# A change to a kernel

A Trainium2 kernel in raw Bass. Each change is traced through the code before it is run; then its result is given, and at the end why.

## The inputs

From the reference program:

~~~python
kernel_name = 'mk_adaln_d2_jaxref_r8_3477c4'
~~~

The reference program's inputs, by name, type and shape:

~~~text
L0_attn_x: float32 [8, 512, 128]
L0_attn_Wq: float32 [128, 128]
L0_attn_bq: float32 [128]
L0_attn_Wk: float32 [128, 128]
L0_attn_bk: float32 [128]
L0_attn_Wv: float32 [128, 128]
L0_attn_bv: float32 [128]
L0_attn_Wo: float32 [128, 128]
L0_attn_bo: float32 [128]
L0_attn_conv_w: float32 [8, 1, 3]
L0_attn_conv_b: float32 [8]
L0_ffn_g1: float32 [128]
L0_ffn_be1: float32 [128]
L0_ffn_mix_w: float32 [128, 128]
L0_ffn_mix_b: float32 [128]
L0_ffn_g2: float32 [128]
L0_ffn_be2: float32 [128]
L0_ffn_router_w: float32 [128, 8]
L0_ffn_w1: float32 [8, 128, 512]
L0_ffn_b1: float32 [8, 512]
L0_ffn_w2: float32 [8, 512, 128]
L0_ffn_b2: float32 [8, 128]
L0_c: float32 [8, 128]
L0_wmod: float32 [128, 768]
L1_attn_in_proj_w: float32 [512, 128]
L1_attn_conv_w: float32 [256, 1, 4]
L1_attn_conv_b: float32 [256]
L1_attn_x_proj_w: float32 [288, 256]
L1_attn_dt_proj_w: float32 [256, 256]
L1_attn_dt_proj_b: float32 [256]
L1_attn_A_log: float32 [256, 16]
L1_attn_D: float32 [256]
L1_attn_out_proj_w: float32 [128, 256]
L1_ffn_router_w: float32 [128, 8]
L1_ffn_router_b: float32 [8]
L1_ffn_w_c_fc: float32 [8, 128, 512]
L1_ffn_b_c_fc: float32 [8, 1, 512]
L1_ffn_w_gate: float32 [8, 128, 512]
L1_ffn_b_gate: float32 [8, 1, 512]
L1_ffn_w_c_proj: float32 [8, 512, 128]
L1_ffn_b_c_proj: float32 [8, 1, 128]
L1_c: float32 [8, 128]
L1_wmod: float32 [128, 768]
~~~

## The kernel

This version passes the check below. Parts that the changes do not touch are left out, as marked.

~~~python
from contextlib import ExitStack
import numpy as np
# ... lines 3 to 9 stand in the diff
P = 128
NT = S // P
HEADS, HD = 8, 16
TOPK = int(S * 0.2)
SCALE = 0.25 * 1.25
W_LO, W_HI = 25.0, 31.0
E, F = 8, 512
FC = F // P
# ... lines 18 to 23 stand in the diff
K_PART = (0, 1, 2, 0, 1, 2, 0, 1)
LOG1P = (0.99999999, -0.49999893, 0.3332971, -0.24951616, 0.19663274, -0.15269667, 0.10543624, -0.05637361,
         0.01954253, -0.00317606)
TILES = NT * HEADS
# ... lines 28 to 35 left out
FULL = (TOPK + 7) // 8
class Signal:
    def __init__(self, sem, per=1, unit=1):
        self.sem, self.per, self.unit, self.n = sem, per, unit, 0
    def up(self, ins):
        ins.then_inc(self.sem, self.unit)
        self.n += 1
        return ins
    def at(self, b, i=0):
        assert b * self.per + i >= 0
        return self.sem, (b * self.per + i + 1) * self.unit
    def all(self, b):
        return self.at(b, self.per - 1)
# ... lines 49 to 51 left out
    def up(self, ins):
        ins.then_inc(self.sem, 1)
        self.n += 1
        return self.n
    def settle(self):
        self.eng.wait_ge(self.sem, self.n)
# ... lines 58 to 60 left out
def emit(nc, ctx, A, out):
    sb = lambda name, shape, dt=F32: ctx.enter_context(nc.sbuf_tensor(name, shape, dt))
    ps = lambda name, shape, dt=F32: ctx.enter_context(nc.psum_tensor(name, shape, dt))
    pe, act, dve, pool, sp = nc.tensor, nc.scalar, nc.vector, nc.gpsimd, nc.sync
    sem = lambda name: ctx.enter_context(nc.semaphore("s_" + name))
    sig = lambda name, per=1, unit=1: Signal(sem(name), per, unit)
    od, oa = Own(dve, sem("dve")), Own(act, sem("act"))
    s_rare = sem("rare")
    ident = sb("ident", [P, P]); ones_block = sb("ones_block", [P, P])
    onehot = sb("onehot", [3 * 32, 32, P], BF16)
    stacker = sb("stacker", [E, 3 * 32])
    fold = sb("fold", [P, 32])
    zero_bf = sb("zero_bf", [P, S], BF16)
    iota_rev = sb("iota_rev", [P, NT, E])
# ... lines 75 to 80 stand in the diff
             ("cT", [P, 2, B]), ("A_log", [P, DC, NS]))
    LATER = (("mix_w", [P, P]), ("g1", [P, 1]), ("be1", [P, 1]), ("g2", [P, 1]), ("be2", [P, 1]), ("mix_b", [P, 1]),
             ("router0", [P, E]), ("router1", [P, E]), ("router1_b", [P, E]), ("b1T", [P, E * FC]), ("bfcT", [P, E * FC]),
             ("bgT", [P, E * FC]), ("b2", [E, D]), ("bproj", [E, D]), ("in_projT", [P, 2 * DI]), ("m_cw", [P, DC, 4]),
             ("m_cb", [P, DC]), ("m_D", [P, DC]), ("x_projT", [P, DC, DI + 6 * NS]), ("dt_projT", [P, DC, DI]),
# ... lines 86 to 96 stand in the diff
    W1, W2 = WF, WP
    upw = [sig(f"upw{s}", 12, 16) for s in range(2)]
    downw = [sig(f"downw{s}", 8, 16) for s in range(2)]
    def up_at(b, layer, e):
        return upw[e % 2].at(b, (e // 2, 4 + 2 * (e // 2) + 1)[layer])
    def down_at(b, layer, e):
        return downw[e % 2].at(b, 4 * layer + e // 2)
    def sp_up_weights(m):
        layer, e = m // E % 2, m % E
        if m >= 2 * E * B:
            return
        for t, name in (((W1, "w1"),), ((WF, "wfc"), (WG, "wgate")))[layer]:
            upw[e % 2].up(sp.dma_start(t[e % 2][:], A[name][e]))
    def sp_down_weights(m):
        layer, e = m // E % 2, m % E
        if m >= 2 * E * B:
            return
        downw[e % 2].up(sp.dma_start(WP[e % 2][:], A[("w2", "wproj")[layer]][e]))
# ... lines 115 to 126 left out
    att, rest = Space("att", 1), Space("rest", 5)
    in_tiles = lambda t: t[:].rearrange("p (a b) -> p a b", b=P)
    xr = [sb(f"xr{i}", [P, NT, D]) for i in range(3)]
# ... lines 130 to 132 left out
    QT = sb("QT", [P, S]); KT = sb("KT", [P, S])
# ... lines 134 to 160 left out
    below, masked, weighed, gathered = sig("below", TILES), sig("masked", TILES), sig("weighed", TILES), sig("gathered", TILES)
    summed, folded, keyed = sig("summed", GROUPS), sig("folded", GROUPS), sig("keyed", GROUPS)
    pooled, pool_ps, padded = sig("pooled"), sig("pool_ps"), sig("padded")
    scored, emph, expd = sig("scored", TILES), sig("emph", TILES), sig("expd", TILES)
    pturned, carried, mixed = sig("pturned", TILES), sig("carried", TILES), sig("mixed", TILES)
    shared, shareT, chosen, divided = sig("shared", NT), sig("shareT", NT), sig("chosen", NT), sig("divided", NT)
    proj_ps, projected, outT, attended = sig("proj_ps"), sig("projected"), sig("outT"), sig("attended")
# ... lines 168 to 206 stand in the diff
        loaded.up(sp.dma_start(wmod, A["wmod"].rearrange("l p n -> p l n")))
        xin.up(sp.dma_start(xr[0][:], A["x"][0].rearrange("(j p) d -> p j d", p=P)))
        for n, _ in LATER:
            late.up(sp.dma_start(wts[n][:], A[n]))
# ... lines 211 to 216 stand in the diff
                                    pattern=[[-1, P]], channel_multiplier=1))
        built.up(pool.memset(halfs[:], -0.5))
        built.up(pool.memset(ones_block[:], 1.0 / (S * W_LO))); pool.wait_ge(*built.at(0, 3))
        ob = ones_block[:].rearrange("p (g d) -> p g d", d=HD)
        built.up(pool.affine_select(out=ob, in_=ob, compare_op=ALU.is_ge, fill=0.0, base=0,
                                    pattern=[[-HD, HEADS], [0, HD]], channel_multiplier=1)); pool.wait_ge(*built.at(0, 4))
        built.up(pool.affine_select(out=ob, in_=ob, compare_op=ALU.is_ge, fill=0.0, base=HD - 1,
                                    pattern=[[HD, HEADS], [0, HD]], channel_multiplier=-1))
        built.up(pool.memset(zero_bf[:], 0.0))
        built.up(pool.memset(ones_col[:], 1.0))
        built.up(pool.memset(minus_big[:], 0.0)); pool.wait_ge(*built.at(0, 8))
        built.up(pool.affine_select(out=minus_big[:], in_=minus_big[:], compare_op=ALU.not_equal, fill=-BIG, base=0,
                                    pattern=[[-1, P]], channel_multiplier=1))
        built.up(pool.memset(fold[:], 0.0)); pool.wait_ge(*built.at(0, 10))
        ff = fold[:].rearrange("p (h d) -> p h d", d=HD)
        for a in range(3):
            built.up(pool.affine_select(out=ff, in_=ff, compare_op=ALU.not_equal, fill=1.0, base=-HD * a,
# ... lines 234 to 239 stand in the diff
        for a in range(3):
            hot.up(pool.affine_select(out=onehot[:], in_=onehot[:], compare_op=ALU.not_equal, fill=1.0, base=-32 * a,
                                      pattern=[[-1, 32], [0, P]], channel_multiplier=1)); pool.wait_ge(*hot.at(0, 2 + 2 * a))
            hot.up(pool.affine_select(out=stacker[:], in_=stacker[:], compare_op=ALU.not_equal, fill=1.0, base=32 * a,
                                      pattern=[[-1, 96]], channel_multiplier=1)); pool.wait_ge(*hot.at(0, 3 + 2 * a))
    def act_setup():
        act.wait_ge(*loaded.all(0))
        siluc.up(act.activation(wts["cT"][:], wts["cT"][:], ACT.Silu))
        siluc.up(act.activation(Aneg[:], wts["A_log"][:], ACT.Exp))
    def pe_setup():
        pe.wait_ge(*loaded.all(0))
        pe.wait_ge(*siluc.at(0, 0))
        for l in range(2):
            for j in range(6):
                mm = pe.matmul(att.bank[l][:, j * B:(j + 1) * B], wmod[:, l, j * P:(j + 1) * P], wts["cT"][:, l, :], start=True, stop=True)
            modp.up(mm)
        bop.up(pe.matmul(att.bank[3][:, 0:1], wts["Wo"][:], wts["bv"][:], start=True, stop=True))
    def dve_setup():
        for n in range(8 * FULL):
# ... lines 259 to 264 stand in the diff
        ready.up(dve.tensor_scalar(Aneg[:], Aneg[:], -1.0, None, ALU.mult))
        ready.up(dve.tensor_scalar(wts["bq"][:], wts["bq"][:], SCALE, None, ALU.mult))
        for l in range(2):
            dve.wait_ge(*modp.at(0, l))
            od.up(dve.tensor_copy(modT[l][:], att.bank[l][:, 0:6 * B].rearrange("p (j b) -> p b j", b=B))); od.settle()
            for j in (1, 4):
                od.up(dve.tensor_scalar(modT[l][:, :, j:j + 1], modT[l][:, :, j:j + 1], 1.0, None, ALU.add))
            od.settle()
            od.up(dve.tensor_scalar(sgn[:], modT[l][:], 0.0, 2.0, ALU.is_ge, ALU.mult)); od.settle()
            od.up(dve.tensor_scalar(sgn[:], sgn[:], 1.0, None, ALU.subtract)); od.settle()
            od.up(dve.tensor_tensor(stA[:], modT[l][:], sgn[:], ALU.mult)); od.settle()
            od.up(dve.tensor_scalar(stA[:], stA[:], 0.25, None, ALU.max)); od.settle()
            od.up(dve.tensor_tensor(modT[l][:, :, 2:3], stA[:, :, 2:3], sgn[:, :, 2:3], ALU.mult))
            ready.up(dve.tensor_tensor(modT[l][:, :, 5:6], stA[:, :, 5:6], sgn[:, :, 5:6], ALU.mult))
            od.settle()
# ... lines 280 to 285 stand in the diff
        eng.wait_ge(*ready.all(0))
        eng.wait_ge(*loaded.all(0))
    def pe_norm(w, b, k):
        yield 1.0
        yield 1.0
        for j in range(NT):
            pe.wait_ge(*w.normal.at(b, k * NT + j))
            mm = pe.transpose(in_tiles(w.bank[0])[:, j, :], w.nrm[:, j, :], ident[:])
# ... lines 294 to 297 left out
    def act_norm(w, b, k, scale, shift, dst):
        yield 1.0
        yield 1.0
        yield 1.0
        yield 1.0
        act.wait_ge(*w.turned.at(b, k))
        w.normed.up(act.activation(dst[:], w.bank[0][:], ACT.Identity, bias=shift, scale=scale))
        yield 2.0
# ... lines 306 to 335 left out
    def sp_stack(b, half):
        sp.wait_ge(*splitted.at(b, half))
        if b or half:
            sp.wait_ge(*stacked.at(b, 6 * half - 1))
# ... lines 340 to 343 left out
        sp.wait_ge(*bounced.at(b, 6 * half + 5))
        if half:
            sp.wait_ge(*below.all(b))
        elif b:
            sp.wait_ge(*scored.all(b - 1))
        for n, dst, order in ((0, ks, K_PART), (1, qs, Q_PART)):
# ... lines 350 to 356 left out
    def pe_prepare(b):
        bk = att.bank
# ... lines 359 to 362 left out
        for j in range(NT):
            mm = pe.matmul(bk[2][:, j * P:(j + 1) * P], att.hT[:, j * P:(j + 1) * P], wts["Wv"][:], start=True, stop=True)
# ... lines 365 to 368 left out
        for j in range(NT):
            mm = pe.transpose(in_tiles(bk[0])[:, j, :], in_tiles(att.c[1])[:, j, :], ident[:])
# ... lines 371 to 374 left out
        for j in range(NT):
            mm = pe.matmul(bk[3][:, 0:P], att.nrm[:, j, :], att.nrm[:, j, :], start=j == 0, stop=j == NT - 1)
        gram_ps.up(mm)
        pe.wait_ge(*qt.at(b))
        for j in range(NT):
            mm = pe.transpose(in_tiles(bk[0])[:, j, :], QT[:, j * P:(j + 1) * P], ident[:])
# ... lines 381 to 396 left out
        for _ in pe_refill(b, 0):
            yield 0.6
    def act_prepare(b):
        bk, mod = att.bank, modT[0][:, b]
# ... lines 401 to 424 left out
        for _ in act_refill(b, 0):
            yield 0.6
    def dve_prepare(b):
        bk, (c0, c1, c2) = att.bank, att.c
# ... lines 429 to 481 left out
        for _ in range(2 * GT):
# ... lines 483 to 485 left out
        for cost in (2.0, 1.0, 1.0, 2.0, 1.0, 1.0, 1.0, 1.0, 1.0, 2.0, 2.0, 1.0, 4.0, 9.0):
            yield cost
        for _ in range(2 * GT):
            yield 0.6
    def sp_prepare(b):
        for cost in (1.0, 1.0, 1.0, 1.0, 2.0, 2.0, 1.0, 1.0, 2.0, 1.0, 1.0, 1.0, 1.0, 1.0, 2.0, 2.0, 1.0):
            yield cost
        yield from sp_stack(b, 0)
        for _ in range(2 * GT):
# ... lines 495 to 535 left out
        for _ in between:
# ... lines 537 to 556 left out
        for _ in between:
# ... lines 558 to 648 left out
        for _ in between:
# ... lines 650 to 659 left out
        for _ in between:
# ... lines 661 to 706 left out
        sl, fl, few = slice(lo, hi), flagf[:, g], flag[:, g]
# ... lines 708 to 774 left out
        for _ in between:
# ... lines 776 to 781 left out
        for _ in between:
# ... lines 783 to 792 left out
        for _ in between:
# ... lines 794 to 799 left out
        for _ in between:
# ... lines 801 to 804 left out
        for cost in (1.0, 1.0, 1.0, 1.0, 4.0, 9.0):
# ... lines 806 to 810 left out
        for cost in (1.0, 1.0, 1.0, 4.0, 9.0):
# ... lines 812 to 833 left out
    def sp_rescale(b):
        if b + 1 < B:
            if b >= 2:
                sp.wait_ge(*sent.at(b - 2))
            xin.up(sp.dma_start(xr[(b + 1) % 3][:], A["x"][b + 1].rearrange("(j p) d -> p j d", p=P)))
        for _ in range(4):
# ... lines 840 to 928 left out
    def pe_project(b):
        bk = att.bank
        pe.wait_ge(*divided.all(b))
# ... lines 932 to 960 left out
    def pe_add(b, n):
        pe.wait_ge(*out0.at(b, n))
        turned_back.up(pe_turn(in_tiles(rest.c[0]), rest.bank[1]))
        yield 1.0
        yield 2.0
    def dve_add(b, n):
        yield 1.0
        dve.wait_ge(*turned_back.at(b, 2 + n))
        added.up(dve.tensor_tensor(xr[b % 3][:], xr[b % 3][:], in_tiles(rest.bank[1]), ALU.add))
        yield 2.0
    def idle_add():
        yield 1.0
        yield 2.0
    def dve_split_stacked(src, last):
        od.up(dve.tensor_copy(cpart[:], src)); od.settle()
        od.up(dve.tensor_tensor(cres[:], src, cpart[:], ALU.subtract)); od.settle()
        od.up(dve.tensor_copy(cmid[:], cres[:])); od.settle()
        od.up(dve.tensor_copy(cpart[32:64], cmid[32:64]))
        last.up(dve.tensor_tensor(cpart[64:96], cres[64:96], cmid[64:96], ALU.subtract))
    def pe_spread(e, bank):
        return pe.matmul(bank[:], onehot[:, e, :], cpart[:], start=True, stop=True)
    def pe_close(bank):
        return pe.matmul(bank[:], zero_bf[:, 0:P], zero_bf[:], start=False, stop=True)
    def bcast(v):
        return v[:].rearrange("p (j a) -> p j a", a=1).broadcast_to([P, NT, E])
    def dve_first_max(src, oh, vmax, scratch):
        od.up(dve.tensor_reduce(vmax[:], src[:], AX.X, ALU.max)); od.settle()
        od.up(dve.tensor_tensor(scratch[:], src[:], bcast(vmax), ALU.is_equal)); od.settle()
        od.up(dve.tensor_tensor(scratch[:], scratch[:], iota_rev[:], ALU.mult)); od.settle()
        od.up(dve.tensor_reduce(sv["m"][:], scratch[:], AX.X, ALU.max)); od.settle()
        od.up(dve.tensor_tensor(oh[:], scratch[:], bcast(sv["m"]), ALU.is_equal)); od.settle()
# ... lines 992 to 996 left out
    def pe_mixture0(b):
        bk, (c0, c1, c2) = rest.bank, rest.c
# ... lines 999 to 1013 left out
        for _ in range(5):
            yield 1.0
        pe.wait_ge(*chosenT.at(b))
# ... lines 1017 to 1020 left out
        pe.wait_ge(*ct_ready.at(b))
# ... lines 1022 to 1027 left out
        mod = modT[0][:, b]
# ... lines 1029 to 1039 left out
        for _ in range(5):
            yield 1.0
        yield 2.0
    def dve_mixture0(b):
        bk, (c0, c1, c2) = rest.bank, rest.c
# ... lines 1045 to 1047 left out
        dve.wait_ge(*turned_back.at(b, 0))
# ... lines 1049 to 1055 left out
        dve.wait_ge(*turned_back.at(b, 1))
# ... lines 1057 to 1069 left out
        od.up(dve.tensor_tensor(sm["lg"][:], sm["p"][:], sm["oh1"][:], ALU.subtract)); od.settle()
# ... lines 1071 to 1075 left out
        dve.wait_ge(*chosenT_ps.at(b))
        ct_ready.up(dve.tensor_copy(CT, bk[1][0:E]))
        yield 1.0
        dve.wait_ge(*stack_ps.at(b, 0))
# ... lines 1080 to 1085 left out
        for _ in range(3):
            yield 1.0
        yield from pool_norm(rest, b, 2)
        for _ in range(7):
            yield 1.0
        yield 2.0
    def pe_experts0(b):
        bk, n_all = rest.bank, E * FC
        pe.wait_ge(*stacks.at(b, 0))
        spread0.up(pe_spread(0, bk[2]))
        yield 1.0
        for n in range(n_all + 3):
            if n >= 3:
                e, c = (n - 3) // FC, (n - 3) % FC
                pe.wait_ge(*weighed0.at(b, n - 3))
                if c == 0:
                    pe.wait_ge(*down_at(b, 0, e))
# ... lines 1103 to 1118 left out
        bk, n_all = rest.bank, E * FC
# ... lines 1120 to 1138 left out
    def dve_experts0(b):
# ... lines 1140 to 1144 left out
        dve.wait_ge(*y0.at(b))
# ... lines 1146 to 1149 left out
        n_all = E * FC
# ... lines 1151 to 1163 left out
    def sp_experts0(b):
        yield 1.0
        for n in range(E * FC + 3):
            if n >= 3 and (n - 3) % FC == FC - 1:
                sp.wait_ge(*down0.at(b, n - 3))
                sp_down_weights(2 * E * b + (n - 3) // FC + 2)
            if n % FC == 0 and 0 < n:
                sp.wait_ge(*up0.at(b, n - 1))
# ... lines 1172 to 1175 left out
    def pe_mamba(b):
        bk = rest.bank
# ... lines 1178 to 1188 left out
        for m in range(DC):
            pe.wait_ge(*xed.at(b, DC - 1))
            if m == 0:
                pe.wait_ge(*split_in.all(b))
# ... lines 1193 to 1201 left out
        pe.wait_ge(*dins.all(b))
        for m in range(DC):
            for k in range(DC):
                mm = pe.matmul(bk[m][:], wts["dt_projT"][:, k, m * P:(m + 1) * P], din[k], start=k == 0, stop=k == DC - 1)
            dt_ps.up(mm)
            yield 1.0
        pe.wait_ge(*stacks.at(b, 1))
        pe.matmul(bk[2][:], zero_bf[:, 0:P], zero_bf[:], start=True, stop=False)
        for _ in range(3 + len(LOG1P) - 1):
# ... lines 1211 to 1213 left out
        bk = rest.bank
# ... lines 1215 to 1235 left out
        for _ in range(DC + 1):
# ... lines 1237 to 1239 left out
        softe.up(act.activation(e, e, ACT.Exp, scale=-1.0))
        for _ in range(2 + len(LOG1P) - 1):
            yield 1.0
        yield 2.0
    def dve_mamba(b):
        bk, c2 = rest.bank, rest.c[2]
        c = ((rest.c[0], rest.c[1]), (rest.c[2], cbs[0]))
        dve.wait_ge(*added.at(b, 0))
# ... lines 1248 to 1264 left out
        dve.wait_ge(*stack_ps.at(b, 1))
# ... lines 1266 to 1287 left out
        for _ in range(2 * DC + 2 * DC):
# ... lines 1289 to 1294 left out
        for _ in range(DC):
# ... lines 1296 to 1298 left out
        for _ in range(3 + len(LOG1P) - 1):
# ... lines 1300 to 1302 left out
    def pe_states(b):
        bk = rest.bank
# ... lines 1305 to 1326 left out
        for k in range(DC):
            yield 1.0
            pe.wait_ge(*yzd.at(b, k))
            mm = pe.matmul(bk[0][:], wts["out_projT"][:, k, :], yz[k], start=k == 0, stop=k == DC - 1)
# ... lines 1331 to 1335 left out
        bk = rest.bank
# ... lines 1337 to 1370 left out
    def dve_states(b):
        bk, (c0, c1, c2) = rest.bank, rest.c
# ... lines 1373 to 1393 left out
        for k in range(DC):
# ... lines 1395 to 1397 left out
            else:
                dve.wait_ge(*addedY.all(b))
# ... lines 1400 to 1405 left out
    def pool_states(b):
# ... lines 1407 to 1428 left out
        for _ in range(DC + 2):
            yield 1.0
        yield from idle_add()
    def pe_mixture1(b):
        bk = rest.bank
        yield from pe_norm(rest, b, 4)
        pe.wait_ge(*rest.normed.at(b, 4))
# ... lines 1436 to 1721 stand in the diff
            costs = [next(e, None) for e in engines]
            assert len(set(costs)) == 1, costs
            if costs[0] is None:
                return
            yield costs[0]
    def prepare(b):
        yield from lockstep(pe_prepare(b), act_prepare(b), dve_prepare(b), pool_prepare(b), sp_prepare(b))
    def attend(b):
# ... lines 1730 to 1732 left out
        yield from lockstep(pe_project(b), act_project(b), dve_project(b))
    def att_turn(b):
        yield from attend(b)
        if b + 1 < B:
            yield from prepare(b + 1)
    def the_rest(b):
        yield from lockstep(pe_mixture0(b), act_mixture0(b), dve_mixture0(b), pool_mixture0(b))
# ... lines 1740 to 1746 stand in the diff
        while first or second:
            if second is None or (first is not None and done_first / first_work <= done_second / second_work):
                cost = next(first, None)
                first, done_first = (first, done_first + cost) if cost is not None else (None, done_first)
            else:
                cost = next(second, None)
# ... lines 1753 to 1755 left out
    for eng in (pe, act, dve, pool, sp):
        started(eng)
    for _ in prepare(0):
        pass
    pool_one_hots()
# ... lines 1761 to 1766 stand in the diff
        together(att_turn(b + 1), ATT_WORK, the_rest(b), REST_WORK)
    for _ in the_rest(B - 1):
        pass
    sp.wait_ge(*sent.at(B - 1))
# ... lines 1771 to 1811 left out
~~~

## The check

Each version is built for the chip and then run in the instruction-level simulator with its race detector on. The run must end, and the outputs must be finite and agree with the reference within bounds. A version can fail by a data race, a semaphore race, a deadlock, NaN or inf, wrong values, a read of memory that it has not written, or a refusal by the build. The simulator fills memory that was never written with NaN and refuses most reads of bytes that still belong to an earlier tile.

## Change 1, to the kernel above

~~~diff
--- before.py
+++ after.py
@@ -3,7 +3,7 @@
 import concourse.bass as bass
 from concourse import mybir
 from concourse.alu_op_type import AluOpType as ALU
-F32, BF16, F16, I32 = mybir.dt.float32, mybir.dt.bfloat16, mybir.dt.float16, mybir.dt.int32
+F32, BF16, F16, I32, U32 = mybir.dt.float32, mybir.dt.bfloat16, mybir.dt.float16, mybir.dt.int32, mybir.dt.uint32
 ACT = mybir.ActivationFunctionType
 AX = mybir.AxisListType
 B, S, D = 8, 512, 128
@@ -18,6 +18,9 @@
 DI, NS = 256, 16
 DC = DI // P
 CAP = int(1.2 * 2 * S // E)
+SLOTS = E * CAP
+CHUNKS = (SLOTS + P - 1) // P
+PICKS = 2 * NT
 LN_EPS = 1e-5
 BIG = 1e30
 Q_PART = (0, 0, 0, 1, 1, 1, 2, 2)
@@ -75,6 +78,10 @@
     halfs = sb("halfs", [P, NT])
     minus_big = sb("minus_big", [P, P], BF16)
     ones_col = sb("ones_col", [P, 1])
+    upto = sb("upto", [P, P], BF16); ones_bf = sb("ones_bf", [P, P], BF16)
+    base = sb("base", [P, PICKS, E]); spare = sb("spare", [P, PICKS], U32)
+    slots = nc.dram_tensor("slots", (SLOTS + PICKS * P, D), F32, kind="Internal").ap()
+    results = nc.dram_tensor("results", (CHUNKS * P, D), F32, kind="Internal").ap()
     places = sb("places", [P, 8 * FULL])
     EARLY = (("Wq", [P, P]), ("Wk", [P, P]), ("Wv", [P, P]), ("WoA", [P, P]), ("WoB", [P, P]), ("Wo", [P, P]),
              ("bq", [P, 1]), ("bk", [P, 1]), ("bv", [P, 1]), ("bo", [P, 1]), ("attn_cb", [P, 1]), ("attn_cw", [P, 3]),
@@ -86,11 +93,13 @@
              ("dt_b", [P, DC]), ("out_projT", [P, DC, D]))
     wts = {n: sb("w_" + n, shape) for n, shape in EARLY + LATER}
     loaded, late = sig("loaded", len(EARLY) + 1, 16), sig("late", len(LATER), 16)
-    built, hot, cleared = sig("built", 14), sig("hot", 8), sig("cleared", 8 * FULL + E + 7)
+    built, hot, cleared = sig("built", 18), sig("hot", 8), sig("cleared", 8 * FULL + 2 * E + 7)
     siluc, modp, bop, ready = sig("siluc", 2), sig("modp", 2), sig("bop"), sig("ready", 5)
     modT = [sb(f"modT{l}", [P, B, 6]) for l in range(2)]
     stA = sb("stA", [P, B, 6]); sgn = sb("sgn", [P, B, 6])
     gbo = sb("gbo", [P, B]); bo2 = sb("bo2", [P, 1])
+    gbh = sb("gbh", [P, B]); gbb = sb("gbb", [P, B, E])
+    wiped, turnedP, gbs = sig("wiped", 5, 16), sig("turnedP"), sig("gbs", 2)
     Aneg = sb("Aneg", [P, DC, NS])
     WF = [sb(f"WF_{s}", [P, F]) for s in range(2)]; WG = [sb(f"WG_{s}", [P, F]) for s in range(2)]
     WP = [sb(f"WP_{s}", [P, FC, D]) for s in range(2)]
@@ -168,39 +177,45 @@
     sil2, gat2, hfc2, hg2 = (sb(n, [P, 2, S]) for n in ("sil", "gat", "hfc", "hg"))
     sil, gat, hfc, hg = ([t[:, u] for u in range(2)] for t in (sil2, gat2, hfc2, hg2))
     cbs = [sb(f"cbs{i}", [P, S]) for i in range(4)]
-    sm = {n: sb("sm_" + n, [P, NT, E]) for n in ("lg", "p", "t", "oh1", "oh2", "pw1", "pw2", "c")}
+    sm = {n: sb("sm_" + n, [P, NT, E]) for n in ("lg", "p", "t", "oh1", "oh2", "c")}
     sv = {n: sb("sv_" + n, [P, NT]) for n in ("m", "s", "r", "v1", "v2", "p1", "p2")}
-    CT, WT, OT = hfc[0][0:E], hg[0][0:E], rest.c[1][0:E]
+    CT = hfc[0][0:E]
     cols = sb("cols", [P, 4, DC, S])
-    rows4 = cols[0:E]
-    ohT, pwT, cum, tmpT = (rows4[:, n] for n in range(4))
-    one_row = sil2[0:E].rearrange("e u t -> e (u t)")
     cpart = sb("cpart", [3 * 32, S], BF16); cmid = sb("cmid", [3 * 32, S], BF16)
-    dpart = sb("dpart", [E, S], BF16); cres = sb("cres", [3 * 32, S])
-    junk = rest.c[0]
-    hst = [sb(f"hst{i}", [P, FC]) for i in range(2)]
-    yst = sb("yst", [P, E]); ystT = sb("ystT", [E, D])
+    cres = sb("cres", [3 * 32, S])
+    oh12 = sb("oh12", [P, PICKS, E], BF16)
+    at_f = sb("at_f", [P, PICKS, E]); beyond = sb("beyond", [P, PICKS], I32)
+    slot, goes = sb("slot", [P, PICKS], U32), sb("goes", [P, PICKS], U32)
+    flat = lambda t: t[:].rearrange("p u t -> p (u t)")
+    room = cols[:].rearrange("p n c t -> p (n c t)")
+    tokT, resT = room[:, 0:CHUNKS * P], room[:, 2 * CHUNKS * P:3 * CHUNKS * P]
+    rowsS = room[:, CHUNKS * P:2 * CHUNKS * P].rearrange("p (c d) -> p c d", d=D)
+    back = room[:, 0:PICKS * P].rearrange("p (m d) -> p m d", d=D)
+    wide = FC * CAP
+    prods = [flat(hg2)[:, 0:wide], flat(gat2)[:, 0:wide]]
+    acts = [flat(sil2)[:, 0:wide], flat(hfc2)[:, 0:wide]]
+    hid = [flat(hfc2)[:, wide + u * CAP:wide + (u + 1) * CAP] for u in range(2)]
     xpad = [sb(f"xpad{k}", [P, 3 + S]) for k in range(DC)]
     xi, sz, dl, dtx = (cols[:, n] for n in range(4))
     din, yz = hfc, hg
     bB, cB = cbs[0:2], cbs[2:4]
     dA, dBx, hs, hc = sil, gat + [rest.c[0][:], rest.c[1][:]], hfc, hg
-    turned_back, added = sig("turned_back", 5), sig("added", 3)
+    turned_back, added, out1 = sig("turned_back", 4), sig("added", 2), sig("out1", NT)
     mix_ps, mixd, lg_ps, expl, expld = sig("mix_ps"), sig("mixd"), sig("lg_ps", 2), sig("expl", 2), sig("expld", 2)
-    chosenT, chosenT_ps, ct_ready, stack_ps, stacks = sig("chosenT"), sig("chosenT_ps"), sig("ct_ready"), sig("stack_ps", 3), sig("stacks", 3)
+    chosenT, chosenT_ps, ct_ready, stack_ps, stacks = sig("chosenT"), sig("chosenT_ps"), sig("ct_ready"), sig("stack_ps", 2), sig("stacks", 2)
     spread0, cb0, up0, gated, weighed0, down0 = sig("spread0", E), sig("cb0", E), sig("up0", E * FC), sig("gated", E * FC), sig("weighed0", E * FC), sig("down0", E * FC)
-    y0, out0 = sig("y0"), sig("out0", 3)
+    y0, out0 = sig("y0"), sig("out0", 2)
     proj_in, split_in, conved, xed = sig("proj_in", 4), sig("split_in", 4), sig("conved", 2), sig("xed", 2)
     din_ps, dins, dt_ps, dts = sig("din_ps", 2), sig("dins", 2), sig("dt_ps", 2), sig("dts")
     soft, softe, stepped, y_open, zeroed = sig("soft"), sig("softe"), sig("stepped"), sig("y_open"), sig("zeroed")
     spreadB, spreadC, keptB, keptC = sig("spreadB", NS), sig("spreadC", NS), sig("keptB", NS), sig("keptC", NS)
     decays, inputs, scans, seen, summedY = sig("decays", 2 * NS), sig("inputs", 2 * NS), sig("scans", 2 * NS), sig("seen", 2 * NS), sig("summedY", NS)
     addedY, y_done, yzd, m_ps = sig("addedY", NS), sig("y_done"), sig("yzd", 2), sig("m_ps")
-    rows_ready, rowsT, rows_d, rows_a, wt_ready, ones_set = sig("rows_ready"), sig("rowsT"), sig("rows_d"), sig("rows_a"), sig("wt_ready"), sig("ones_set")
-    spreadW, keptW, spreadS, keptS = sig("spreadW", E), sig("keptW", E), sig("spreadS", E), sig("keptS", E)
-    up1, kept1, up2, joined, tanhs, doubled = (sig(n, E * FC) for n in ("up1", "kept1", "up2", "joined", "tanhs", "doubled"))
-    weighed1, starred, down1 = sig("weighed1", E * FC), sig("starred", E * FC), sig("down1", E * FC)
-    last_ps, lasts, lastT_ps, lastT, y1 = sig("last_ps", E), sig("lasts", E), sig("lastT_ps"), sig("lastT"), sig("y1")
+    picked1, counts1, routed, sent_in, slotted = sig("picked1"), sig("counts1"), sig("routed", 2), sig("sent_in", PICKS, 16), sig("slotted", 1, 16)
+    tok_ps, tok = sig("tok_ps", 3), sig("tok", 3)
+    up1, kept1, joined = (sig(n, E * FC) for n in ("up1", "kept1", "joined"))
+    tanhs, doubled, down1, resd = (sig(n, E) for n in ("tanhs", "doubled", "down1", "resd"))
+    res_ps, res_rows, stored, fetched = sig("res_ps", 3), sig("res_rows", 3), sig("stored", 1, 16), sig("fetched", PICKS, 16)
     def sp_setup():
         for n, _ in EARLY:
             loaded.up(sp.dma_start(wts[n][:], A[n]))
@@ -211,6 +226,10 @@
         for m in range(2):
             sp_up_weights(m)
             sp_down_weights(m)
+        sp.wait_ge(*built.at(0, 6))
+        for n in range(5):
+            wiped.up(sp.dma_start(slots[0:CHUNKS * P].rearrange("(p n r) d -> p n (r d)", p=P, n=5)[:, n],
+                                  zero_bf[:].bitcast(F32)))
     def pool_setup():
         built.up(pool.memset(ident[:], 0.0)); pool.wait_ge(*built.at(0, 0))
         built.up(pool.affine_select(out=ident[:], in_=ident[:], compare_op=ALU.not_equal, fill=1.0, base=0,
@@ -234,6 +253,11 @@
                                         pattern=[[-64, 2], [-1, HD]], channel_multiplier=1))
             if a < 2:
                 pool.wait_ge(*built.at(0, 11 + a))
+        built.up(pool.memset(ones_bf[:], 1.0))
+        built.up(pool.memset(upto[:], 1.0)); pool.wait_ge(*built.at(0, 15))
+        built.up(pool.affine_select(out=upto[:], in_=upto[:], compare_op=ALU.is_ge, fill=0.0, base=0,
+                                    pattern=[[1, P]], channel_multiplier=-1))
+        built.up(pool.iota(spare[:], pattern=[[P, PICKS]], base=SLOTS, channel_multiplier=1))
     def pool_one_hots():
         hot.up(pool.memset(onehot[:], 0.0)); pool.wait_ge(*hot.at(0, 0))
         hot.up(pool.memset(stacker[:], 0.0)); pool.wait_ge(*hot.at(0, 1))
@@ -259,6 +283,7 @@
             cleared.up(dve.memset(places[:, n:n + 1], float(n + 1)))
         for e in range(E):
             cleared.up(dve.memset(iota_rev[:, :, e:e + 1], float(E - e)))
+            cleared.up(dve.memset(base[:, :, e:e + 1], float(CAP * e - 1)))
         for tz in (Vp, Qpad, pool_pad, xpad[0], xpad[1], rexp, cmid):
             cleared.up(dve.memset(tz[:], 0.0))
         dve.wait_ge(*siluc.at(0, 1))
@@ -280,6 +305,13 @@
         dve.wait_ge(*bop.at(0))
         od.up(dve.tensor_tensor(bo2[:], att.bank[3][:, 0:1], wts["bo"][:], ALU.add)); od.settle()
         ready.up(dve.tensor_scalar(gbo[:], modT[0][:, :, 2], bo2[:], None, ALU.mult))
+    def pe_late():
+        turnedP.up(pe.transpose(rest.bank[0][:, 0:E], wts["bproj"][:], ident[0:E, 0:E]))
+    def dve_late():
+        gbs.up(dve.tensor_scalar(gbh[:], modT[1][:, :, 5], 0.5, None, ALU.mult))
+        dve.wait_ge(*turnedP.at(0))
+        gbs.up(dve.tensor_tensor(gbb[:], modT[1][:, :, 5:6].broadcast_to([P, B, E]),
+                                 rest.bank[0][:, 0:E].rearrange("p (a e) -> p a e", a=1).broadcast_to([P, B, E]), ALU.mult))
     def started(eng):
         eng.wait_ge(*built.all(0))
         eng.wait_ge(*cleared.all(0))
@@ -1436,286 +1468,215 @@
         lg_ps.up(pe_router("router1"))
         yield 1.0
         yield 2.5
+        pe.wait_ge(*picked1.at(b))
+        pe.matmul(bk[1][:, 0:PICKS * E], upto[:], oh12[:].rearrange("p m e -> p (m e)"), start=True, stop=False)
+        for m in range(PICKS - 1):
+            n = PICKS - 1 - m
+            mm = pe.matmul(bk[1][:, (m + 1) * E:PICKS * E], ones_bf[:], oh12[:, m:m + 1, :].broadcast_to([P, n, E]),
+                           start=False, stop=m == PICKS - 2)
+        counts1.up(mm)
+        yield 1.0
         yield 2.5
-        pe.wait_ge(*rows_ready.at(b))
-        for bank, name in zip(bk, ("oh1", "oh2", "pw1", "pw2")):
-            for j in range(NT):
-                mm = pe.transpose(in_tiles(bank)[0:E, j, :], sm[name][:, j, :], ident[:])
-        rowsT.up(mm)
-        for _ in range(5):
-            yield 2.5
-        pe.wait_ge(*wt_ready.at(b))
-        stack_ps.up(pe.matmul(bk[2][0:96, :], stacker[:], CT, start=True, stop=True))
-        yield 1.0
-        pe.matmul(bk[3][:], wts["bproj"][:], WT, start=True, stop=False)
+        yield 3.0
+        pe.wait_ge(*slotted.at(b))
+        for n, bank in enumerate((bk[0], bk[1], bk[3])):
+            for c in range(4 * n, min(4 * n + 4, CHUNKS)):
+                mm = pe.transpose(in_tiles(bank)[:, c % 4, :], rowsS[:, c, :], ident[:])
+            tok_ps.up(mm)
         yield 2.0
     def act_mixture1(b):
         bk = rest.bank
-        yield from act_norm(rest, b, 4, modT[1][:, b, 4:5], modT[1][:, b, 3:4], rest.hT)
+        mod = modT[1][:, b]
+        yield from act_norm(rest, b, 4, mod[:, 4:5], mod[:, 3:4], rest.hT)
         yield 1.0
         yield 2.5
         act.wait_ge(*expl.at(b, 1))
         expld.up(act.activation(sv["r"][:], sv["s"][:], ACT.Exp))
+        yield 1.0
         yield 2.5
-        yield 2.5
-        act.wait_ge(*rowsT.at(b))
-        for i in range(2):
-            a = act.activation(pwT[:, i, :], bk[2 + i][0:E], ACT.Copy)
-            (oa.up if i == 0 else rows_a.up)(a)
-        for _ in range(4):
-            yield 2.5
-        yield 1.0
+        yield 3.0
+        for n, bank in enumerate((bk[0], bk[1], bk[3])):
+            w = min(S, CHUNKS * P - n * S)
+            act.wait_ge(*tok_ps.at(b, n))
+            tok.up(act.activation(tokT[:, n * S:n * S + w], bank[:, 0:w], ACT.Identity, bias=mod[:, 3:4], scale=mod[:, 4:5]))
         yield 2.0
     def dve_mixture1(b):
         bk = rest.bank
+        oh1, oh2 = oh12[:, 0:NT], oh12[:, NT:PICKS]
         dve.wait_ge(*added.at(b, 1))
         yield from dve_norm(rest, b, 4, xr[b % 3])
         yield 1.0
         dve.wait_ge(*lg_ps.at(b, 1))
         od.up(dve.tensor_tensor(sm["lg"][:], logits, wts["router1_b"][:].rearrange("p (a e) -> p a e", a=1).broadcast_to([P, NT, E]), ALU.add)); od.settle()
-        dve_first_max(sm["lg"], sm["oh1"], sv["v1"], sm["t"])
-        od.up(dve.scalar_tensor_tensor(sm["p"][:], sm["oh1"][:], -BIG, sm["lg"][:], ALU.mult, ALU.add)); od.settle()
-        dve_first_max(sm["p"], sm["oh2"], sv["v2"], sm["t"])
+        dve_first_max(sm["lg"], oh1, sv["v1"], sm["t"])
+        od.up(dve.scalar_tensor_tensor(sm["p"][:], oh1, -BIG, sm["lg"][:], ALU.mult, ALU.add)); od.settle()
+        dve_first_max(sm["p"], oh2, sv["v2"], sm["t"])
+        picked1.up(dve.tensor_tensor(sm["oh1"][:], oh1, oh2, ALU.add))
         expl.up(dve.tensor_tensor(sv["s"][:], sv["v2"][:], sv["v1"][:], ALU.subtract))
         yield 2.5
-        yield 2.5
+        yield 1.0
+        dve.wait_ge(*counts1.at(b))
+        at = bk[1][:, 0:PICKS * E].rearrange("p (m e) -> p m e", e=E)
+        od.up(dve.scalar_tensor_tensor(at_f[:], at, float(CAP), oh12[:], ALU.is_gt, ALU.mult)); od.settle()
+        with nc.allow_low_precision(reason="whole numbers"):
+            od.up(dve.tensor_reduce(beyond[:], at_f[:], AX.X, ALU.add)); od.settle()
+        od.up(dve.scalar_tensor_tensor(at_f[:], at, float(CAP), base[:], ALU.min, ALU.add)); od.settle()
+        od.up(dve.tensor_tensor(at_f[:], at_f[:], oh12[:], ALU.mult)); od.settle()
+        with nc.allow_low_precision(reason="whole numbers"):
+            routed.up(dve.tensor_reduce(slot[:], at_f[:], AX.X, ALU.add))
+        dve.wait_ge(*routed.at(b, 0))
+        od.up(dve.tensor_copy(goes[:], slot[:])); od.settle()
+        routed.up(dve.copy_predicated(goes[:], beyond[:], spare[:]))
         dve.wait_ge(*expld.at(b, 1))
         od.up(dve.tensor_scalar(sv["s"][:], sv["r"][:], 1.0, None, ALU.add)); od.settle()
         od.up(dve.reciprocal(sv["p1"][:], sv["s"][:])); od.settle()
-        od.up(dve.tensor_tensor(sv["p2"][:], sv["p1"][:], sv["r"][:], ALU.mult)); od.settle()
-        od.up(dve.tensor_tensor(sm["pw1"][:], sm["oh1"][:], bcast(sv["p1"]), ALU.mult))
-        rows_ready.up(dve.tensor_tensor(sm["pw2"][:], sm["oh2"][:], bcast(sv["p2"]), ALU.mult))
+        od.up(dve.tensor_tensor(sv["p2"][:], sv["p1"][:], sv["r"][:], ALU.mult))
         yield 2.5
-        dve.wait_ge(*rowsT.at(b))
-        for i in range(2):
-            od.up(dve.tensor_copy(ohT[:, i, :], bk[i][0:E]))
-        od.up(dve.memset(one_row, 1.0)); od.settle()
-        yield 2.5
-        fl = lambda v: v.rearrange("e c t -> e (c t)")
-        dve.wait_ge(*rows_a.at(b))
-        od.up(dve.tensor_tensor_scan(fl(cum), one_row, fl(ohT), 0.0, ALU.mult, ALU.add)); od.settle()
-        for dst, test, what in ((CT, ALU.is_le, pwT), (OT, ALU.is_gt, pwT), (dpart, ALU.is_equal, ohT)):
-            od.up(dve.scalar_tensor_tensor(fl(tmpT), fl(cum), float(CAP), fl(what), test, ALU.mult)); od.settle()
-            od.up(dve.tensor_tensor(dst[:], tmpT[:, 0, :], tmpT[:, 1, :], ALU.add)); od.settle()
-            yield 2.5
-        wt_ready.up(dve.tensor_tensor(WT, pwT[:, 0, :], pwT[:, 1, :], ALU.add))
-        yield 1.0
-        dve.wait_ge(*stack_ps.at(b, 2))
-        dve_split_stacked(bk[2][0:96, :], stacks)
+        yield 3.0
         yield 2.0
     def pool_mixture1(b):
         yield from pool_norm(rest, b, 4)
         yield 1.0
-        for _ in range(7):
-            yield 2.5
-        yield 1.0
-        yield 2.0
-    def beside(n, aside):
-        if n >= 3:
-            next(aside, None)
-    def pe_aside(b, third):
-        for e in range(E):
-            if e + 1 < E:
-                yield from pe_weigh(b, e + 1, third)
-            else:
-                for _ in range(3):
-                    yield
-            for _ in range(3):
-                yield
-            pe.wait_ge(*starred.at(b, FC * e + FC - 1))
-            if e + 1 < E:
-                pe.wait_ge(*keptS.at(b, e + 1))
-            else:
-                pe.wait_ge(*lasts.at(b, e - 1))
-            for k in range(FC):
-                mm = pe.matmul(third[:, 0:1], WP[e % 2][:, k, :], hst[e % 2][:, k:k + 1], start=k == 0, stop=k == FC - 1)
-            last_ps.up(mm)
-            yield
-            yield
-    def pe_weigh(b, e, third):
-        if e == 1:
-            pe.wait_ge(*keptS.at(b, 0))
-        if e >= 2:
-            pe.wait_ge(*lasts.at(b, e - 2))
-        spreadW.up(pe_spread(e, third))
-        yield
-        yield
-        pe.wait_ge(*keptW.at(b, e))
-        spreadS.up(pe.matmul(third[:], onehot[0:E, e, :], dpart[:], start=True, stop=True))
-        yield
-    def act_weigh(b, e, third):
-        u = e % 2
-        yield
-        act.wait_ge(*spreadW.at(b, e))
-        if e >= 2:
-            act.wait_ge(*weighed1.at(b, FC * (e - 1) - 1))
-        keptW.up(act.activation(cbs[2 * u][:], third[:], ACT.Copy, scale=0.5))
-        yield
-        yield
-        act.wait_ge(*spreadS.at(b, e))
-        if e >= 2:
-            act.wait_ge(*starred.at(b, FC * (e - 1) - 1))
-        keptS.up(act.activation(cbs[2 * u + 1][:], third[:], ACT.Copy, scale=0.5))
-    def act_aside(b, third):
-        for e in range(E):
-            if e + 1 < E:
-                yield from act_weigh(b, e + 1, third)
-            else:
-                for _ in range(3):
-                    yield
-            for _ in range(5):
-                yield
-    def dve_aside(b, third):
-        for e in range(E):
-            for _ in range(7):
-                yield
-            dve.wait_ge(*last_ps.at(b, e))
-            lasts.up(dve.tensor_copy(yst[:, e:e + 1], third[:, 0:1]))
-            yield
+        yield 2.5
+        yield 1.0
+        yield 2.5
+        pool.wait_ge(*routed.at(b, 1))
+        if b == 0:
+            pool.wait_ge(*wiped.all(0))
+        for m in range(PICKS):
+            sent_in.up(pool.indirect_dma_start(slots, bass.IndirectOffsetOnAxis(ap=goes[:, m:m + 1], axis=0),
+                                               rest.nrm[:, m % NT, :], None))
+        yield 3.0
+        yield 2.0
+    def sp_mixture1(b):
+        for cost in (1.0, 1.0, 1.0, 1.0, 2.0, 1.0, 2.5, 1.0, 2.5):
+            yield cost
+        sp.wait_ge(*sent_in.all(b))
+        slotted.up(sp.dma_start(rowsS, slots[0:CHUNKS * P].rearrange("(c p) d -> p c d", p=P)))
+        yield 3.0
+        yield 2.0
+    STEPS1 = E * FC + 9
     def pe_experts1(b):
-        (hbank, gbank, third), total = rest.bank[0:3], rest.bank[3]
-        n_all = E * FC
-        pe.wait_ge(*stacks.at(b, 2))
-        for _ in pe_weigh(b, 0, third):
-            yield 1.0
-        aside = pe_aside(b, third)
-        for n in range(n_all + 4):
+        bk, n_all = rest.bank, E * FC
+        for n in range(STEPS1):
             e, c = n // FC, n % FC
             if n < n_all:
-                if n:
-                    pe.wait_ge(*kept1.at(b, n - 1))
+                if n == 0:
+                    pe.wait_ge(*tok.at(b, 2))
+                if n >= 2:
+                    pe.wait_ge(*joined.at(b, n - 2))
                 if c == 0:
                     pe.wait_ge(*up_at(b, 1, e))
-                up1.up(pe.matmul(hbank[:], WF[e % 2][:, c * P:(c + 1) * P], rest.hT[:], start=True, stop=True))
-            beside(n, aside)
+                x = tokT[:, e * CAP:(e + 1) * CAP]
+                pe.matmul(bk[n % 2][:, 0:CAP], WF[e % 2][:, c * P:(c + 1) * P], x, start=True, stop=True)
+                up1.up(pe.matmul(bk[n % 2][:, CAP:2 * CAP], WG[e % 2][:, c * P:(c + 1) * P], x, start=True, stop=True))
+            if n >= 7 and (n - 7) % FC == 0 and (n - 7) // FC < E:
+                e = (n - 7) // FC
+                pe.wait_ge(*doubled.at(b, e))
+                pe.wait_ge(*down_at(b, 1, e))
+                if e >= 3:
+                    pe.wait_ge(*resd.at(b, e - 3))
+                for k in range(FC):
+                    mm = pe.matmul(bk[3][:, (e % 3) * CAP:(e % 3 + 1) * CAP], WP[e % 2][:, k, :], acts[e % 2][:, k * CAP:(k + 1) * CAP],
+                                   start=k == 0, stop=k == FC - 1)
+                down1.up(mm)
             yield 1.3
-            if n < n_all:
-                if n:
-                    pe.wait_ge(*joined.at(b, n - 1))
-                up2.up(pe.matmul(gbank[:], WG[e % 2][:, c * P:(c + 1) * P], rest.hT[:], start=True, stop=True))
-            if n >= 3 and n - 3 < n_all:
-                m = n - 3
-                pe.wait_ge(*weighed1.at(b, m))
-                if m % FC == 0:
-                    pe.wait_ge(*down_at(b, 1, m // FC))
-                down1.up(pe.matmul(total[:], WP[m // FC % 2][:, m % FC, :], gat[m % 2], start=False, stop=False))
-            beside(n, aside)
-            yield 1.3
-        yield 2.0
-        pe.wait_ge(*lasts.all(b))
-        lastT_ps.up(pe.transpose(rest.bank[0][0:E, 0:P], yst[:], ident[:]))
-        yield 2.5
-        yield 2.5
-        pe.wait_ge(*lastT.at(b))
-        y1.up(pe.matmul(total[:], ystT[:], OT, start=False, stop=True))
-        yield 2.5
-        yield from pe_add(b, 2)
+        pe.wait_ge(*resd.all(b))
+        for n in range(3):
+            for c in range(4 * n, min(4 * n + 4, CHUNKS)):
+                w = min(P, SLOTS - c * P)
+                mm = pe.transpose(in_tiles(bk[n])[0:w, c % 4, :], resT[:, c * P:c * P + w], ident[:])
+            res_ps.up(mm)
+        yield 3.0
+        yield 5.0
+        yield 5.0
+        yield 2.0
     def act_experts1(b):
-        (hbank, gbank, third), total = rest.bank[0:3], rest.bank[3]
-        n_all = E * FC
-        for _ in act_weigh(b, 0, third):
-            yield 1.0
-        aside = act_aside(b, third)
-        for n in range(n_all + 4):
-            beside(n, aside)
-            yield 1.3
+        bk, n_all = rest.bank, E * FC
+        act.wait_ge(*gbs.all(0))
+        for n in range(STEPS1):
             if n < n_all:
                 act.wait_ge(*up1.at(b, n))
                 if n >= 2:
                     act.wait_ge(*joined.at(b, n - 2))
-                kept1.up(act.activation(hfc[n % 2], hbank[:], ACT.Identity, bias=wts["bfcT"][:, n:n + 1]))
-            if 0 <= n - 1 < n_all:
-                m = n - 1
-                act.wait_ge(*joined.at(b, m))
-                if m >= 2:
-                    act.wait_ge(*starred.at(b, m - 2))
-                    act.wait_ge(*weighed1.at(b, m - 2))
-                tanhs.up(act.activation(sil[m % 2], hg[m % 2], ACT.Tanh, scale=0.5))
-            beside(n, aside)
+                kept1.up(act.activation(hid[n % 2], bk[n % 2][:, 0:CAP], ACT.Identity, bias=wts["bfcT"][:, n:n + 1]))
+            if n >= 4 and (n - 4) % FC == 0 and (n - 4) // FC < E:
+                e = (n - 4) // FC
+                act.wait_ge(*joined.at(b, FC * e + FC - 1))
+                if e >= 2:
+                    act.wait_ge(*down1.at(b, e - 2))
+                tanhs.up(act.activation(acts[e % 2], prods[e % 2], ACT.Tanh, scale=0.5))
+            if n >= 8 and (n - 8) % FC == 0 and (n - 8) // FC < E:
+                e = (n - 8) // FC
+                act.wait_ge(*down1.at(b, e))
+                resd.up(act.activation(resT[:, e * CAP:(e + 1) * CAP], bk[3][:, (e % 3) * CAP:(e % 3 + 1) * CAP], ACT.Identity,
+                                       bias=gbb[:, b, e:e + 1], scale=gbh[:, b:b + 1]))
             yield 1.3
-        yield 2.0
-        for _ in range(3):
-            yield 2.5
-        yield from idle_add()
+        for n in range(3):
+            w = min(4, CHUNKS - 4 * n)
+            act.wait_ge(*res_ps.at(b, n))
+            if n < 2:
+                res_rows.up(act.activation(rowsS[:, 4 * n:4 * n + 4, :], in_tiles(bk[n]), ACT.Copy))
+            else:
+                oa.up(act.activation(rowsS[:, 8, :], bk[n][:, 0:P], ACT.Copy))
+                res_rows.up(act.activation(rowsS[0:SLOTS - 9 * P, 9, :], bk[n][0:SLOTS - 9 * P, P:2 * P], ACT.Copy))
+        yield 3.0
+        yield 5.0
+        yield 5.0
+        yield 2.0
     def dve_experts1(b):
-        (hbank, gbank, third), total = rest.bank[0:3], rest.bank[3]
-        n_all = E * FC
-        for _ in range(3):
-            yield 1.0
-        aside = dve_aside(b, third)
-        for n in range(n_all + 4):
-            if 0 <= n - 1 < n_all:
-                m = n - 1
-                dve.wait_ge(*up2.at(b, m))
-                dve.wait_ge(*kept1.at(b, m))
-                if m >= 2:
-                    dve.wait_ge(*doubled.at(b, m - 2))
-                joined.up(dve.scalar_tensor_tensor(hg[m % 2], gbank[:], wts["bgT"][:, m:m + 1], hfc[m % 2], ALU.add, ALU.mult))
-            if 0 <= n - 2 < n_all:
-                m = n - 2
-                dve.wait_ge(*tanhs.at(b, m))
-                doubled.up(dve.scalar_tensor_tensor(sil[m % 2], sil[m % 2], 1.0, hg[m % 2], ALU.add, ALU.mult))
-            beside(n, aside)
+        bk, n_all = rest.bank, E * FC
+        for n in range(STEPS1):
+            if n < n_all:
+                e, c = n // FC, n % FC
+                dve.wait_ge(*kept1.at(b, n))
+                if c == 0 and e >= 2:
+                    dve.wait_ge(*doubled.at(b, e - 2))
+                joined.up(dve.scalar_tensor_tensor(prods[e % 2][:, c * CAP:(c + 1) * CAP], bk[n % 2][:, CAP:2 * CAP],
+                                                   wts["bgT"][:, n:n + 1], hid[n % 2], ALU.add, ALU.mult))
+            if n >= 5 and (n - 5) % FC == 0 and (n - 5) // FC < E:
+                e = (n - 5) // FC
+                dve.wait_ge(*tanhs.at(b, e))
+                doubled.up(dve.scalar_tensor_tensor(acts[e % 2], acts[e % 2], 1.0, prods[e % 2], ALU.add, ALU.mult))
             yield 1.3
-            if 0 <= n - 2 < n_all:
-                m = n - 2
-                e = m // FC
-                dve.wait_ge(*doubled.at(b, m))
-                dve.wait_ge(*keptS.at(b, e))
-                if e >= 2:
-                    dve.wait_ge(*last_ps.at(b, e - 2))
-                if m:
-                    dve.wait_ge(*starred.at(b, m - 1))
-                starred.up(dve.tensor_tensor_reduce(junk[:], sil[m % 2], cbs[2 * (e % 2) + 1][:], 1.0, 0.0, ALU.mult, ALU.add,
-                                                    hst[e % 2][:, m % FC:m % FC + 1]))
-            beside(n, aside)
+        yield 3.0
+        yield 5.0
+        yield 5.0
+        dve.wait_ge(*fetched.all(b))
+        x = xr[b % 3]
+        for i, p in enumerate(("p1", "p2")):
+            for j in range(NT):
+                done = (od if i == 0 else out1).up(dve.scalar_tensor_tensor(x[:, j, :], back[:, i * NT + j, :], sv[p][:, j:j + 1], x[:, j, :],
+                                                                             ALU.mult, ALU.add))
+            if i == 0:
+                od.settle()
+        yield 2.0
+    def pool_experts1(b):
+        for n in range(STEPS1):
             yield 1.3
-        yield 2.0
-        yield 2.5
-        dve.wait_ge(*lastT_ps.at(b))
-        lastT.up(dve.tensor_copy(ystT[:], rest.bank[0][0:E, 0:P]))
-        yield 2.5
-        yield 2.5
-        dve.wait_ge(*y1.at(b))
-        out0.up(dve.tensor_scalar(rest.c[0][:], total[:], modT[1][:, b, 5:6], None, ALU.mult))
-        yield from dve_add(b, 2)
-    def pool_experts1(b):
-        n_all = E * FC
-        for _ in range(3):
-            yield 1.0
-        for n in range(n_all + 4):
+        yield 3.0
+        yield 5.0
+        pool.wait_ge(*stored.at(b))
+        for m in range(PICKS):
+            fetched.up(pool.indirect_dma_start(back[:, m, :], None, results, bass.IndirectOffsetOnAxis(ap=slot[:, m:m + 1], axis=0)))
+        yield 5.0
+        yield 2.0
+    def sp_experts1(b):
+        for n in range(STEPS1):
+            if n % FC == 0 and 0 < n <= E * FC:
+                sp.wait_ge(*up1.at(b, n - 1))
+                sp_up_weights(2 * E * b + E + n // FC + 1)
+            if n >= 8 and (n - 8) % FC == 0 and (n - 8) // FC < E:
+                sp.wait_ge(*down1.at(b, (n - 8) // FC))
+                sp_down_weights(2 * E * b + E + (n - 8) // FC + 2)
             yield 1.3
-            if 0 <= n - 2 < n_all:
-                m = n - 2
-                e = m // FC
-                pool.wait_ge(*doubled.at(b, m))
-                pool.wait_ge(*keptW.at(b, e))
-                if m >= 2:
-                    pool.wait_ge(*down1.at(b, m - 2))
-                weighed1.up(pool.tensor_tensor(gat[m % 2], sil[m % 2], cbs[2 * (e % 2)][:], ALU.mult))
-            yield 1.3
-        yield 2.0
-        for _ in range(3):
-            yield 2.5
-        yield from idle_add()
-    def sp_experts1(b):
-        for _ in range(3):
-            yield 1.0
-        for n in range(E * FC + 4):
-            if n % FC == 0 and 0 < n <= E * FC:
-                sp.wait_ge(*up2.at(b, n - 1))
-                sp_up_weights(2 * E * b + E + n // FC + 1)
-            yield 1.3
-            if n % FC == 3 and n > FC:
-                sp.wait_ge(*last_ps.at(b, n // FC - 1))
-                sp.wait_ge(*down1.at(b, n - FC))
-                sp_down_weights(2 * E * b + E + n // FC + 1)
-            yield 1.3
-        yield 2.0
-        for _ in range(3):
-            yield 2.5
-        yield from idle_add()
-        sp.wait_ge(*added.at(b, 2))
+        yield 3.0
+        sp.wait_ge(*res_rows.all(b))
+        stored.up(sp.dma_start(results.rearrange("(c p) d -> p c d", p=P), rowsS))
+        yield 5.0
+        yield 5.0
+        yield 2.0
+        sp.wait_ge(*out1.all(b))
         sent.up(sp.dma_start(out[b].rearrange("(j p) d -> p j d", p=P), xr[b % 3][:]))
     def lockstep(*engines):
         while True:
@@ -1740,7 +1701,7 @@
         yield from lockstep(pe_experts0(b), act_experts0(b), dve_experts0(b), pool_experts0(b), sp_experts0(b))
         yield from lockstep(pe_mamba(b), act_mamba(b), dve_mamba(b), pool_mamba(b))
         yield from lockstep(pe_states(b), act_states(b), dve_states(b), pool_states(b))
-        yield from lockstep(pe_mixture1(b), act_mixture1(b), dve_mixture1(b), pool_mixture1(b))
+        yield from lockstep(pe_mixture1(b), act_mixture1(b), dve_mixture1(b), pool_mixture1(b), sp_mixture1(b))
         yield from lockstep(pe_experts1(b), act_experts1(b), dve_experts1(b), pool_experts1(b), sp_experts1(b))
     def together(first, first_work, second, second_work):
         done_first = done_second = 0.0
@@ -1761,6 +1722,8 @@
     pe.wait_ge(*hot.all(0))
     for eng in (pe, act, dve, pool):
         eng.wait_ge(*late.all(0))
+    pe_late()
+    dve_late()
     for _ in att_turn(0):
         pass
     for b in range(B - 1):
~~~

### Trace

1. The diff, hunk by hunk.
 - Imports U32. Constants: CAP = int(153.6) = 153, SLOTS = 1224, CHUNKS = 10, PICKS = 8.
 - New SBUF: `upto`, `ones_bf`, `base`, `spare`. New DRAM: `slots` (2248 x 128) and `results` (1280 x 128).
 - `built` 14 to 18, `cleared` +8; new `wiped`, `turnedP`, `gbs`, `gbh`, `gbb`.
 - Views of `cols`, `hfc2`, `hg2`, `gat2`, `sil2`; `turned_back` 5 to 4, `added` and `out0` 3 to 2, `stack_ps` and `stacks` 3 to 2.
 - Setup: five wiping DMAs, three constants, `base` memsets, `pe_late`, `dve_late`.
 - `mixture1` routes tokens by indirect DMA; `experts1` runs on 153 packed columns and gathers back.
 - `sp_mixture1` joins the lockstep.

2. Setup counts. `built` index 6 is `memset(zero_bf)`, index 13 the last fold; then `ones_bf` 14, `upto` 15, its select 16, iota 17. `built.at(0, 15)` is therefore the right wait, and 18 matches. `cleared` gains one `base` memset per expert. The wipe covers rows 0..1279 with r = 2, so [128, 256] fp32 against `zero_bf` bitcast from 512 bf16 to 256 fp32. Sizes agree.

3. Late setup. PE transposes `bproj` [8,128] into `rest.bank[0][:, 0:8]`; DVE waits `turnedP` and reads one PSUM input. Both engines have waited on `late`. Does a later PE write of that bank pass the DVE read? The rest of batch 0 starts from attention output, after later DVE work that PE waits for. ACT waits `gbs.all(0)` before using `gbh` and `gbb`.

4. Ranks. `upto` keeps p <= k (p the partition, k the column), an inclusive count. Matmul m = 0 adds tile 0 to columns 8..63, m = 6 adds tile 6 to columns 56..63, with stop there. The first matmul writes columns 0..63 with start, so all later ones accumulate. The order is all first picks, then second picks, as in the removed scan over `(c t)`. The output is [P, n*E] while the moving operand is a broadcast [P, n, E]; element counts agree, and whether the builder compares ranks is not shown.

5. Slots. `min(at, 153) + 153e - 1` gives rank-1 within expert e, or its last slot on overflow. The removed code added, for overflow, the result of the token with `cum == CAP`: the same meaning. Overflow writes go to `spare`, 1224 + 128m + p, at most 2247. Destination rows are therefore unique across the eight scatters, which the Trainium skill's DMA page asks for within one DMA. Gather indices are at most 1223. Each `od` result is settled before its reader, and `routed.at(b, 0)` precedes `copy_predicated`. The I32 mask's legality is not stated.

6. The scatter reads `rest.nrm`, which `dve_norm` fills. Is that complete? Pool waits `routed(b,1)`, which follows `counts1`, the router matmul, `normed` and the transposes that waited on `normal`. Ordered. For b = 0 Pool also waits `wiped.all(0)` = 80. SP waits for all eight sends, 128(b+1), a total that no partial increment can meet early. Rows never sent hold zeros.

7. `room` is 4096 columns: `tokT` 0..1279, `rowsS` 1280..2559, `resT` 2560..3839, `back` 0..1023. `back` overlaps `tokT`, but the gathers follow `stored`, which follows `res_rows`, `resd.all` and every read of `tokT`. `hid` occupies 612..917 of `hfc2`, clear of `acts[1]` at 0..611. The tail `rowsS[72:128, 9]` still holds loaded rows, so the store to `results` reads initialized bytes.

8. Token transposes use banks 0, 1, 3. Bank 1's counts were read and settled before `routed`. ACT evacuates 512, 512, 256 columns. PE waits `tok.at(b, 2)` before reusing banks 0 and 1, and the single ACT queue is strict FIFO.

9. Expert trips. n = 0 writes bank 0 columns 0..305; `up1` rises after the second matmul, ACT reads the first half, and DVE reads the second after `kept1`. Two starts clear bits, not the finished data. n = 2 waits `joined(0)`. n = 7 runs down 0 after `doubled(0)` (DVE step 5), `tanhs(0)` (ACT step 4) and `joined(3)`. No cycle. n = 31 runs down 6, n = 35 down 7, n = 36 `resd(7)`; 41 steps cover this.

10. Bank 3 holds three result regions, 459 columns. PE waits only `resd(e-3)`. Can PE write region e+1 while ACT reads region e of the same bank? At step 11+4e PE first waits `joined(9+4e)`, hence `kept1(9+4e)`, issued on ACT after `resd(e)` at step 8+4e. That orders e = 0..5. For e = 6, step 35 has no up matmul: down 7 waits `doubled(7)`, its weights and `resd(4)`. ACT issues `tanhs(7)` before `resd(6)` in step 32, so no wait orders `resd(6)` before down 7.

11. How exposed is that pair? The bytes differ (columns 0..152 read, 153..305 written), so only a bank conflict is possible. The Trainium skill's PSUM page says disjoint columns still collide if simultaneous. After `tanhs(7)`, `resd(6)` handles 153 columns, by the ScalarE formula about 0.4 to 0.5 us. Down 7 first needs `doubled(7)`, 612 fp32 columns on DVE, by the fp32 two-input formula about 0.8 us. Down 6 follows `up1(31)` directly on PE, with `kept1`, `joined` and a 612-column tanh elapsing before `doubled(7)` starts. Overlap in time looks unlikely but is not excluded if down 6 is late.

12. Weights and finish. SP reloads up weights after `up1(4k-1)` and down weights after `down1(e)`, with the old index sequence. PE waits `resd.all`, so banks 0, 1, 2 are free; chunk 9 writes 72 rows, and ACT reads 72. DVE's first pass over `x` is settled before the second, which also covers `p2`. SP waits all four `out1`.

13. Values and schedule. `resd` is 0.5g times (tanh+1)prod plus g·bproj, then weighted by p1 and p2: the old sum. Yields match: mixture1 1, 1, 1, 1, 2, 1, 2.5, 1, 2.5, 3, 2; experts1 41 x 1.3, then 3, 5, 5, 2. Every wait targets something emitted in the same or an earlier stage. `turned_back` uses 0..3, and no printed line still uses a removed index.

14. Weighing. The riskiest access is down 7 into bank 3 beside `resd(6)`. No semaphore closes it; only the longer `doubled(7)` keeps them apart, and the bytes are disjoint. A smaller risk is eight unordered scatters into `slots`, whose rows step 5 shows distinct. No certain fault was found, so a pass is the likelier forecast, with a data race as the main alternative.

Verdict before the run: it passes the check (chance of passing: 64 in 100).

### Result

The version failed with a data race.

~~~text
PsumBankConflict: PSUM bank conflict (core 0): PE WRITE(ps_rest3) and the earlier Activation READ(ps_rest3) both use PSUM bank 7, partitions 0-31, and nothing orders them: the earlier instruction is Activation instruction #555 and engine PE is only synchronized with Activation instructions through #554.
Prior Instruction I-12127 : ACT Activation wait:S[s_down1]>=7 out=[dt.float32@cols_set+3478:[[4096, 128], [1, 153]]] in=[dt.float32@ps_rest3_set:[[512, 128], [1, 153]], dt.float32@gbb_set+6:[[64, 128], [1, 1]], dt.float32@gbh_set:[[8, 128], [1, 1]], 0] func=ActivationFunctionType.Identity  update:S[s_resd]++1
Current Instruction I-12146 :  PE Matmult wait:S[s_resd]>=5 out=[dt.float32@ps_rest3_set+153:[[512, 128], [1, 153]]] in=[dt.float32@hfc_set:[[1024, 128], [1, 153]], dt.float32@WP_1_set:[[512, 128], [1, 128]]] start_tensor_calc=True stop_tensor_calc=False tile_size=(128, 128) tile_position=(0, 0) 
~~~

## Trying a fix

Step 10 found this. I-12127 is `resd(6)`, waiting `s_down1>=7`; I-12146 is down 7, writing `ps_rest3` at +153 after only `s_resd>=5`, which is `resd(4)`. A repair must make every down matmul wait for the previous expert's read of bank 3.

~~~diff
--- before.py
+++ after.py
@@ -1575,6 +1575,6 @@
                 pe.wait_ge(*doubled.at(b, e))
                 pe.wait_ge(*down_at(b, 1, e))
-                if e >= 3:
-                    pe.wait_ge(*resd.at(b, e - 3))
+                if e:
+                    pe.wait_ge(*resd.at(b, e - 1))
                 for k in range(FC):
                     mm = pe.matmul(bk[3][:, (e % 3) * CAP:(e % 3 + 1) * CAP], WP[e % 2][:, k, :], acts[e % 2][:, k * CAP:(k + 1) * CAP],
~~~

Down e now starts after `resd(e-1)`, and ACT's queue covers all older reads of bank 3. `resd(e-1)` stands at step 4+4e and needs only `down1(e-1)`, before down e at step 7+4e, so no cycle arises. No count or space changes. The result transposes, store, gathers and `the_rest` of later batches come after the stop and may hide a second fault, so a pass is likely but not sure. Chance of passing: 77 in 100.

The patched version passed the check.

The pass confirms that `resd(6)` before down 7 was the missing order; nothing ran on a chip. For e = 1 to 6 that order already existed, so only down 7's overlap with `resd(6)` is given up. "A repair must make every down matmul wait" is false: only down 7 lacked it, and separate banks could also serve. "needs only `down1(e-1)`" is false: `tanhs(e)` and its `joined(4e+3)` precede it on ACT, still without a cycle.

## Why change 1 failed

The deciding rule is the Trainium skill's, on its page "PSUM — Partial Sum Buffer": TensorE and ScalarE on one bank and quadrant at the same time collide even at disjoint columns. Before the change, the down matmuls added into `total` in one accumulation, and no ACT line of the expert loop read that bank.

A chip is exposed too: the same page gives `PSUM_COLLISION` and wrong reads if the two overlap. By step 11's estimates overlap would be uncommon, but a late down 6 would allow it.

The trace in hindsight. Step 10 found the exact pair. Steps 11 and 14 then went wrong: step 11 weighed durations, and step 14 concluded "No certain fault was found". It was assumed that likely separation in time could stand in for an order. The check runs a race detector, and `pe.wait_ge(*resd.at(b, e - 3))` together with the order of the `tanhs` and `resd` branches at n = 32 already showed the missing order, whatever the durations.

Step 6 is false in a detail: "Rows never sent hold zeros" is true only for batch 0, because `wiped` runs once and later batches can keep older rows. No slot in use reads those rows. The scatter risk of step 14 was closed by step 5's distinct rows, and the patched version has the same scatters.

To carry over. When results share one PSUM bank at disjoint columns, check each write against another engine's read of an earlier region by bank and 32-partition quadrant, down to the last trips where the other waits of the loop have run out. If nothing orders the two accesses there, that is a fault, however far apart the durations put the two accesses.
